# A change to a kernel

A Trainium2 kernel in Tile for eight cores. Each change is traced through the code before it is run; then its result is given, and at the end why.

## The inputs

From the reference program:

~~~python
kernel_name = 'mk_seq_preln_d1_jaxref_r4_85e362'
_drawn_inputs = setup_float32
def setup_float32(seed: int=0):
    np.random.seed(seed)
    _w = jnp.asarray
    def _L0_attn_setup():
        import jax, jax.numpy as jnp
        import numpy as np
        B, S, D, H = (2, 512, 256, 16)
        HD = D // H
        key = jax.random.key(0)
        ks = jax.random.split(key, 5)
        return {'x': jax.random.normal(ks[0], (B, S, D), dtype=jnp.float32), 'qkv_w': jax.random.normal(ks[1], (3 * D, D), dtype=jnp.float32) * (1.0 / np.sqrt(D)), 'qkv_b': jax.random.normal(ks[2], (3 * D,), dtype=jnp.float32) * 0.02, 'proj_w': jax.random.normal(ks[3], (D, D), dtype=jnp.float32) * (1.0 / np.sqrt(D)), 'proj_b': jax.random.normal(ks[4], (D,), dtype=jnp.float32) * 0.02}
    _L0_attn_in = _L0_attn_setup()
    def _L0_ffn_setup():
        import jax, jax.numpy as jnp
        import numpy as np
        FP8_MAX = 448.0
        key = jax.random.key(0)
        k_x, k_w, k_b = jax.random.split(key, 3)
        B, S, IN, OUT = (4, 2048, 256, 256)
        x = jax.random.normal(k_x, (B, S, IN), dtype=jnp.float32)
        w_fp32 = jax.random.normal(k_w, (OUT, IN), dtype=jnp.float32)
        weight_fp8 = w_fp32.astype(jnp.float8_e4m3fn).astype(jnp.float32)
        bias = jax.random.normal(k_b, (OUT,), dtype=jnp.float32)
        input_scale = jnp.ones((1,), dtype=jnp.float32)
        weight_scale = jnp.ones((1,), dtype=jnp.float32)
        return {'x': x, 'weight_fp8': weight_fp8, 'bias': bias, 'input_scale': input_scale, 'weight_scale': weight_scale}
    _L0_ffn_in = _L0_ffn_setup()
    _d = {'L0_attn_x': _L0_attn_in['x'], 'L0_attn_qkv_w': _L0_attn_in['qkv_w'], 'L0_attn_qkv_b': _L0_attn_in['qkv_b'], 'L0_attn_proj_w': _L0_attn_in['proj_w'], 'L0_attn_proj_b': _L0_attn_in['proj_b'], 'L0_ffn_weight_fp8': _L0_ffn_in['weight_fp8'], 'L0_ffn_bias': _L0_ffn_in['bias'], 'L0_ffn_input_scale': _L0_ffn_in['input_scale'], 'L0_ffn_weight_scale': _L0_ffn_in['weight_scale']}
    _x0 = _d['L0_attn_x']
    _d['L0_attn_x'] = jax.random.normal(jax.random.fold_in(jax.random.key(0), 1), (16, 512, 256), dtype=_x0.dtype)
    del _x0
    return _d
def setup_float32(seed=0):
    import zlib
    import numpy as np
    out = dict(_drawn_inputs(seed))
    spreads = {}
    factors = {}
    for name, (base, spread) in spreads.items():
        noise = np.random.default_rng([zlib.crc32(name.encode()), seed]).standard_normal(out[name].shape)
        drawn = base * np.exp(spread * noise) if base else spread * noise
        out[name] = jnp.asarray(drawn.astype(out[name].dtype))
    for name, factor in factors.items():
        out[name] = (out[name] * factor).astype(out[name].dtype)
    return out
def setup_inputs():
    return {k: jnp.asarray(v).astype(jnp.bfloat16) for k, v in setup_float32(0).items()}
~~~

## The kernel

This version passes the check below.

~~~python
from contextlib import ExitStack
import numpy as np
import concourse.bass as bass
from concourse import mybir
from concourse.masks import make_identity
F32 = mybir.dt.float32
I32 = mybir.dt.int32
BF16 = mybir.dt.bfloat16
ALU = mybir.AluOpType
ACTF = mybir.ActivationFunctionType
P = 128
S = 512
D = 256
H = 16
NB = 2
NT = S // P
GROUPS = [list(range(8))]
CHUNKS = [(0, 0, 2), (0, 2, 2), (1, 0, 2), (1, 2, 1), (1, 3, 1)]
WHOLE, TILES, HALVES = [(0, P, 0, 2 * D)], [(0, P, 0, D), (0, P, D, 2 * D)], [(0, P // 2, 0, D), (P // 2, P, 0, D)]
PARTS = [WHOLE, WHOLE, TILES, [(0, P, 0, D)], HALVES]
DOWN = 2.0**-20
LO, HI, FINITE = 1e-37, 1e30, 1e37
def input_shard_spec():
    return {"L0_attn_x": (("core_a", "core_b", "hbm"), None, None)}
def kernel(tc, ins, outs):
    nc = tc.nc
    eng = mybir.EngineType
    with ExitStack() as es:
        const = es.enter_context(tc.sbuf_pool(name="const", bufs=1))
        every = [const.tile([P, 8, nq * D], BF16, name=f"every{c}") for c, (_, _, nq) in enumerate(CHUNKS)]
        heard = const.tile([2, 8, 4], BF16, name="heard")
        pools = {"work": 2, "small": 4, "ptp": 8}
        pools = [es.enter_context(tc.sbuf_pool(name=n, bufs=k)) for n, k in pools.items()]
        pools += [es.enter_context(tc.psum_pool(name=n, bufs=k)) for n, k in (("psS", 3), ("psO", 1), ("psM", 1))]
        def collective():
            return tc.collective(
                replica_groups=GROUPS, shared_outs=[e[:] for e in [*every, heard]], sems=sum(len(p) for p in PARTS) + 1
            )
        with collective() as cc:
            with tc.manual_schedule(engines={eng.PE, eng.Activation, eng.DVE, eng.Pool}):
                verdict, again = body(tc, nc, const, pools, ins, outs[0], every, heard, cc)
        safe = nc.values_load(verdict(), min_val=0, max_val=1)
        with tc.If(safe < 1):
            with collective() as cc:
                again(cc)
def body(tc, nc, const, pools, ins, out, every, heard, cc):
    work, small, ptp, psS, psO, psM = pools
    x_d = ins["L0_attn_x"]
    bt = const.tile([6, P], BF16, name="bt")
    zeros = const.tile([P, S], BF16, name="zeros")
    nc.gpsimd.memset(zeros[:, 0:2], 0.0)
    nc.vector.memset(zeros[:], 0.0)
    x_sb = [const.tile([P, NT, D], BF16, name=f"x{b}") for b in range(NB)]
    wqkv = const.tile([P, 6, D], BF16, name="wqkv")
    wp = const.tile([P, 2, D], BF16, name="wp")
    wf = const.tile([P, 2, D], BF16, name="wf")
    w_d = ins["L0_attn_qkv_w"].rearrange("(c p) d -> p c d", p=P)
    xr = [x_d[b].rearrange("(p t) d -> p t d", p=P) for b in range(NB)]
    qb = ins["L0_attn_qkv_b"]
    nc.sync.dma_start(out=x_sb[0][:, 0:2, :], in_=xr[0][:, 0:2, :])
    nc.scalar.dma_start(out=wqkv[:, 0:4:2, :], in_=w_d[:, 0:4:2, :])
    nc.sync.dma_start(out=x_sb[0][:, 2:4, :], in_=xr[0][:, 2:4, :])
    nc.scalar.dma_start(out=wqkv[:, 1:4:2, :], in_=w_d[:, 1:4:2, :])
    nc.sync.dma_start(out=wqkv[:, 4:6, :], in_=w_d[:, 4:6, :])
    nc.sync.dma_start(out=bt[:], in_=qb.rearrange("(k p) -> k p", p=P))
    nc.sync.dma_start(out=wp[:], in_=ins["L0_attn_proj_w"].rearrange("(c p) d -> p c d", p=P))
    nc.sync.dma_start(out=wf[:], in_=ins["L0_ffn_weight_fp8"].rearrange("(c p) d -> p c d", p=P))
    pb_row = const.tile([1, 2, D], BF16, name="pb_row")
    nc.sync.dma_start(out=pb_row[:, 0, :], in_=ins["L0_attn_proj_b"].rearrange("(o d) -> o d", o=1))
    nc.sync.dma_start(out=pb_row[:, 1, :], in_=ins["L0_ffn_bias"].rearrange("(o d) -> o d", o=1))
    sc_in = const.tile([P, 2], BF16, name="sc_in")
    for i, n in enumerate(("L0_ffn_input_scale", "L0_ffn_weight_scale")):
        nc.sync.dma_start(out=sc_in[:, i : i + 1], in_=ins[n].rearrange("(o d) -> o d", o=1).to_broadcast([P, 1]))
    nc.sync.dma_start(out=x_sb[1][:], in_=xr[1])
    ident = const.tile([P, P], BF16, name="ident")
    make_identity(nc, ident[:])
    mask = const.tile([P, 2], F32, name="mask")
    iota = const.tile([P, 1], I32, name="iota")
    nc.gpsimd.iota(iota[:], pattern=[[0, 1]], base=0, channel_multiplier=1)
    nhalf = const.tile([P, 8], F32, name="nhalf")
    nc.gpsimd.memset(nhalf[:], -0.5)
    ones = const.tile([P, P], BF16, name="ones")
    nc.gpsimd.memset(ones[:], 1.0)
    vaug = [const.tile([P, NT, H, 32], BF16, name=f"vaug{b}") for b in range(NB)]
    wqkT = const.tile([P, 2, 2, D], BF16, name="wqkT")
    wvT = const.tile([P, 2, D], BF16, name="wvT")
    wpT = const.tile([P, 2, D], BF16, name="wpT")
    wfT = const.tile([P, 2, D], BF16, name="wfT")
    qT = [const.tile([P, 4, S], BF16, name=f"qT{b}") for b in range(NB)]
    kT = [const.tile([P, 2, S], BF16, name=f"kT{b}") for b in range(NB)]
    xn = [const.tile([P, NT, D], BF16, name=f"xn{b}") for b in range(NB)]
    xnT = [const.tile([P, 2, S], BF16, name=f"xnT{b}") for b in range(NB)]
    xb = [const.tile([P, NT, D], F32, name=f"xb{b}") for b in range(NB)]
    A = [const.tile([P, NT, D], BF16, name=f"A{b}") for b in range(NB)]
    R = const.tile([P, NB, NT, 4, 4], F32, name="R")
    MV = const.tile([P, NB, NT, 2], F32, name="MV")
    bqk = const.tile([P, 6], F32, name="bqk")
    bqm = const.tile([P, 2, 2], F32, name="bqm")
    bv = const.tile([P, 2], BF16, name="bv")
    bias_bc = const.tile([P, 2, D], F32, name="bias_bc")
    cs = const.tile([P, 1], F32, name="cs")
    cs_abs = const.tile([P, 1], F32, name="cs_abs")
    cs_neg = const.tile([P, 1], F32, name="cs_neg")
    is2 = const.tile([P, 2], F32, name="is2")
    def ps(pool, tag, shape, dt=F32):
        return pool.tile(shape, dt, name=tag, tag=tag)
    def norm_stats(srcs, mv):
        sts = [small.tile([P, 6], F32, name="st") for _ in srcs]
        for st, s in zip(sts, srcs):
            nc.vector.bn_stats(out=st[:], in_=s)
        for i, st in enumerate(sts):
            nc.vector.bn_aggr(out=mv[:, i, :], in_=st[:])
    def rstd(mv, rs, n, e=nc.gpsimd):
        e.tensor_scalar(out=rs, in0=mv[:, :, 1], scalar1=1.0, scalar2=1e-5, op0=ALU.mult, op1=ALU.add)
        nc.gpsimd.tensor_tensor(out=rs, in0=rs, in1=nhalf[:, :n], op=ALU.pow)
    mv0 = [const.tile([P, 2, 2], F32, name=f"mv0_{i}") for i in range(4)]
    rs0 = [const.tile([P, 2], F32, name=f"rs0_{i}") for i in range(4)]
    def ln_stats(b, hf, e=nc.gpsimd):
        i = 2 * b + hf
        norm_stats([x_sb[b][:, 2 * hf + u, :] for u in range(2)], mv0[i])
        rstd(mv0[i], rs0[i][:], 2, e)
    def ln_norm(b, hf):
        i = 2 * b + hf
        for u in range(2):
            nc.vector.tensor_scalar(
                out=xn[b][:, 2 * hf + u, :], in0=x_sb[b][:, 2 * hf + u, :], scalar1=mv0[i][:, u, 0:1],
                scalar2=rs0[i][:, u : u + 1], op0=ALU.subtract, op1=ALU.mult,
            )
    def ln_norm_pool(b, hf):
        i = 2 * b + hf
        nm = const.tile([P, 2], F32, name=f"nm{i}")
        nc.gpsimd.tensor_tensor(out=nm[:], in0=mv0[i][:, :, 0], in1=rs0[i][:], op=ALU.mult)
        nc.gpsimd.tensor_scalar(out=nm[:], in0=nm[:], scalar1=-1.0, scalar2=0.0, op0=ALU.mult, op1=ALU.add)
        for u in range(2):
            nc.gpsimd.tensor_scalar(
                out=xn[b][:, 2 * hf + u, :], in0=x_sb[b][:, 2 * hf + u, :], scalar1=rs0[i][:, u : u + 1],
                scalar2=nm[:, u : u + 1], op0=ALU.mult, op1=ALU.add,
            )
    def ln_T(b, ts, pool, tag):
        pt = ps(pool, tag, [P, 2, len(ts) * P], BF16)
        for u, t in enumerate(ts):
            for k in range(2):
                nc.tensor.transpose(pt[:, k, u * P : (u + 1) * P], xn[b][:, t, k * P : (k + 1) * P], ident[:])
        nc.vector.tensor_copy(xnT[b][:, :, ts[0] * P : (ts[-1] + 1) * P], pt[:])
    def proj_mm(dst, b, w, G, c0, n):
        for k in range(2):
            nc.tensor.matmul(
                dst, lhsT=wqkT[:, k, w, G * P : (G + 1) * P], rhs=xnT[b][:, k, c0 : c0 + n], start=(k == 0),
                stop=(k == 1), skip_group_check=True,
            )
    def q_evac(pq, b, G, par, c0, n):
        nc.vector.tensor_scalar(
            out=qT[b][:, 2 * G + par, c0 : c0 + n], in0=pq, scalar1=mask[:, par : par + 1],
            scalar2=bqm[:, G, par : par + 1], op0=ALU.mult, op1=ALU.add,
        )
    def kproj(b, G, c0, n):
        pk = ps(psM, "m", [P, n])
        proj_mm(pk[:], b, 1, G, c0, n)
        nc.vector.tensor_scalar_add(kT[b][:, G, c0 : c0 + n], pk[:], bqk[:, 2 + G : 3 + G])
    def qproj(b, G, hf):
        pq = ps(psM, "m", [P, D])
        proj_mm(pq[:], b, 0, G, hf * D, D)
        for par in range(2):
            q_evac(pq[:], b, G, par, hf * D, D)
    def vproj(b, hf):
        vproj_evac(b, hf, vproj_mm(b, hf, psM, "m"))
    def vproj_mm(b, hf, pool, tag):
        pv = ps(pool, tag, [P, 2, D])
        for u in range(2):
            for k in range(2):
                t = 2 * hf + u
                nc.tensor.matmul(
                    pv[:, u, :], lhsT=xnT[b][:, k, t * P : (t + 1) * P], rhs=wvT[:, k, :], start=(k == 0),
                    stop=(k == 1), skip_group_check=True,
                )
        return pv
    def vproj_evac(b, hf, pv):
        nc.vector.tensor_copy(
            vaug[b][:, 2 * hf : 2 * hf + 2, :, 0:16], pv[:].rearrange("p t (h i) -> p t h i", i=16)
        )
    def w_T(pt, w, cs_):
        for k in range(2):
            for i, c in enumerate(cs_):
                nc.tensor.transpose(pt[:, k, i, :], w[:, c, k * P : (k + 1) * P], ident[:])
    def wpf_T():
        pt = ps(psM, "m", [P, 2, 2, 2, P], BF16)
        w_T(pt[:, 0], wp, (0, 1))
        w_T(pt[:, 1], wf, (0, 1))
        for i, wT in enumerate((wpT, wfT)):
            nc.vector.tensor_copy(wT[:].rearrange("p k e -> p (k e)"), pt[:, i].rearrange("p k c e -> p (k c e)"))
    rows = const.tile([1, 2, D], BF16, name="rows")
    rhi = const.tile([1, D], F32, name="rhi")
    def bias_rows():
        pv = ps(psM, "m", [1, D])
        for k in range(2):
            nc.tensor.matmul(pv[:], lhsT=bv[:, k : k + 1], rhs=wpT[:, k, :], start=(k == 0), stop=(k == 1))
        nc.vector.tensor_add(rhi[:], pv[:], pb_row[:, 0, :])
        nc.vector.tensor_copy(rows[:, 0, :], rhi[:])
        nc.vector.tensor_sub(rows[:, 1, :], rhi[:], rows[:, 0, :])
    def scales():
        sin32 = const.tile([P, 1], F32, name="sin32")
        nc.vector.tensor_copy(sin32[:], sc_in[:, 0:1])
        nc.vector.tensor_mul(cs[:], sc_in[:, 0:1], sc_in[:, 1:2])
        isneg = const.tile([P, 1], F32, name="isneg")
        nc.vector.tensor_scalar(out=isneg[:], in0=sin32[:], scalar1=0.0, scalar2=-2.0, op0=ALU.is_lt, op1=ALU.mult)
        nc.vector.tensor_scalar_add(isneg[:], isneg[:], 1.0)
        nc.vector.tensor_mul(cs_abs[:], cs[:], isneg[:])
        nc.vector.tensor_scalar_mul(cs_neg[:], cs_abs[:], -1 / DOWN)
        nc.vector.tensor_mul(is2[:, 0:1], sin32[:], sin32[:])
        nc.vector.tensor_scalar_mul(is2[:, 1:2], is2[:, 0:1], 1e-5)
    def bias_all():
        pb = ps(psM, "m", [P, 2, D])
        for i, (lo, hi) in enumerate(((rows[:, 0, :], rows[:, 1, :]), (pb_row[:, 1, :], None))):
            nc.tensor.matmul(pb[:, i, :], lhsT=ones[0:1, :], rhs=lo, start=True, stop=hi is None, skip_group_check=True)
            if hi is not None:
                nc.tensor.matmul(pb[:, i, :], lhsT=ones[0:1, :], rhs=hi, start=False, stop=True, skip_group_check=True)
        nc.vector.tensor_copy(bias_bc[:], pb[:])
        add_bias(0)
    def add_bias(b):
        nc.gpsimd.tensor_tensor(
            out=xb[b][:], in0=x_sb[b][:], in1=bias_bc[:, 0:1, :].to_broadcast([P, NT, D]), op=ALU.add
        )
    rounds = []
    for c, (b, q0, nq) in enumerate(CHUNKS):
        kn = 4 // nq
        for g in range(4):
            for k0 in range(0, NT, kn):
                rounds.append((c, b, q0, nq, g, list(range(k0, k0 + kn))))
    NR = len(rounds)
    s_tiles, p_tiles = {}, {}
    o_tile = [None]
    def scores(r):
        c, b, q0, nq, g, kts = rounds[r]
        ts = [ps(psS, "s", [P, 2, len(kts), nq * P]) for _ in range(2)]
        s_tiles[r] = ts
        for ki, kt in enumerate(kts):
            for j in range(4):
                nc.tensor.matmul(
                    ts[j // 2][:, j % 2, ki, :], lhsT=kT[b][32 * j : 32 * j + 32, g // 2, kt * P : (kt + 1) * P],
                    rhs=qT[b][32 * j : 32 * j + 32, g, q0 * P : (q0 + nq) * P], start=True, stop=True,
                    skip_group_check=True,
                )
    def exps(r):
        p_tiles[r] = []
        for t in s_tiles.pop(r):
            pT = ptp.tile(list(t.shape), BF16, name="pT", tag="pT")
            nc.scalar.activation(pT[:], t[:], ACTF.Exp, scale=0.25)
            p_tiles[r].append(pT)
    def add_zeros(cols):
        o = o_tile[0][:].rearrange("p a g b c -> p (a g b c)")[:, 0 : 2 * P]
        for _ in range(0, cols, 2 * P):
            nc.tensor.matmul(
                o, lhsT=zeros[:, 0:P], rhs=zeros[:, 0 : 2 * P], start=False, stop=False, skip_group_check=True
            )
    after_R = []
    def pv(r, warm_cols=0, js=range(4), meanwhile=None):
        c, b, q0, nq, g, kts = rounds[r]
        ng = 2 if nq == 1 else 1
        if kts[0] == 0 and g % ng == 0 and js[0] == 0:
            o = ps(*((psM, "m") if r == NR - 2 else (psO, "o")), [P, nq, ng, 4, 32])
            o_tile[0] = o
            nc.tensor.matmul(
                o[:].rearrange("p a g b c -> p (a g b c)"), lhsT=zeros[:, 0:P], rhs=zeros[:, 0 : nq * ng * P],
                start=True, stop=False, skip_group_check=True,
            )
        o = o_tile[0]
        add_zeros(warm_cols)
        pts = p_tiles[r]
        for j in js:
            for ki, kt in enumerate(kts):
                for q in range(nq):
                    nc.tensor.matmul(
                        o[:, q, g % ng, j, :], lhsT=pts[j // 2][:, j % 2, ki, q * P : (q + 1) * P],
                        rhs=vaug[b][:, kt, 8 * (g // 2) + 2 * j + g % 2, :], start=False, stop=(kt == NT - 1),
                        skip_group_check=True,
                    )
        if kts[-1] != NT - 1 or g % ng != ng - 1 or js[-1] != 3:
            return
        if ng == 1:
            rr = R[:, b, q0 : q0 + nq, g, :]
            nc.vector.reciprocal(rr, o[:, :, 0, :, 16])
            nc.vector.tensor_tensor(
                out=A[b][:, q0 : q0 + nq, P * (g // 2) : P * (g // 2) + P].rearrange(
                    "p t (j s i) -> p t j s i", s=2, i=16
                )[:, :, :, g % 2, :],
                in0=o[:, :, 0, :, 0:16], in1=rr.unsqueeze(3).to_broadcast([P, nq, 4, 16]), op=ALU.mult,
            )
        else:
            G = g // 2
            rr = R[:, b, q0, 2 * G : 2 * G + 2, :]
            nc.vector.reciprocal(rr, o[:, 0, :, :, 16])
            while after_R:
                after_R.pop()()
            if meanwhile:
                meanwhile()
            nc.vector.tensor_tensor(
                out=A[b][:, q0, P * G : P * G + P].rearrange("p (j s i) -> p s j i", s=2, i=16),
                in0=o[:, 0, :, :, 0:16], in1=rr.unsqueeze(3).to_broadcast([P, 2, 4, 16]), op=ALU.mult,
            )
    def send(cc, c, res, parts=None):
        b, q0, nq = CHUNKS[c]
        dst = out.rearrange("(r b) (p t) d -> b p r t d", b=NB, p=P)[b][:, :, q0 : q0 + nq, :]
        dst = dst.rearrange("p r t d -> p r (t d)")
        first = sum(len(p) for p in PARTS[:c])
        parts = range(len(PARTS[c])) if parts is None else parts
        for i in parts:
            p0, p1, c0, c1 = PARTS[c][i]
            sem = cc.sems[first + i]
            inc = cc.remote_dma_broadcast_einops(
                every[c][p0:p1, :, c0:c1], res[p0:p1, c0:c1], remote_sem=sem, repeat="R p f -> S p R f"
            )
            cc.wait_inc(sem, inc, acquire=[every[c][p0:p1, :, c0:c1]])
        for i in parts:
            p0, p1, c0, c1 = PARTS[c][i]
            nc.sync.dma_start(out=dst[p0:p1, :, c0:c1], in_=every[c][p0:p1, :, c0:c1])
    results = [const.tile([P, nq * D], BF16, name=f"res{c}") for c, (_, _, nq) in enumerate(CHUNKS)]
    flags = const.tile([P, 4], BF16, name="flags")
    nc.gpsimd.memset(flags[:], 1.0)
    def in_range(e, b):
        r = R[:, b].rearrange("p t g j -> p (t g j)")
        lo, hi = (const.tile([P, 64], F32, name=f"{n}{b}") for n in ("lo", "hi"))
        e.tensor_scalar(out=lo[:], in0=r, scalar1=LO, scalar2=1.0, op0=ALU.is_ge, op1=ALU.mult)
        e.tensor_scalar(out=hi[:], in0=r, scalar1=HI, scalar2=1.0, op0=ALU.is_le, op1=ALU.mult)
        e.tensor_tensor(out=lo[:], in0=lo[:], in1=hi[:], op=ALU.mult)
        return lambda: nc.vector.tensor_reduce(
            out=flags[:, b : b + 1], in_=lo[:], axis=mybir.AxisListType.X, op=ALU.min
        )
    def finite(b, n, flag):
        ok = const.tile([P, n], F32, name=f"ok{b}")
        nc.gpsimd.tensor_scalar(
            out=ok[:], in0=MV[:, b, 0:n, 1], scalar1=FINITE, scalar2=1.0, op0=ALU.is_le, op1=ALU.mult
        )
        for t in range(1, n):
            nc.gpsimd.tensor_tensor(out=ok[:, 0:1], in0=ok[:, 0:1], in1=ok[:, t : t + 1], op=ALU.mult)
        nc.gpsimd.tensor_copy(flag, ok[:, 0:1])
    def tell():
        sums = ps(psM, "m", [2, 4])
        nc.tensor.matmul(sums[:], lhsT=ones[:, 0:2], rhs=flags[:], start=True, stop=True)
        told = const.tile([2, 4], BF16, name="told")
        nc.scalar.copy(told[:], sums[:])
        inc = cc.remote_dma_broadcast_einops(heard[:], told[:], remote_sem=cc.sems[-1], repeat="R p f -> S p R f")
        cc.wait_inc(cc.sems[-1], inc, acquire=[heard[:]])
    def verdict():
        least = const.tile([1, 1], F32, name="least")
        nc.vector.tensor_reduce(out=least[:], in_=heard[0:1], axis=mybir.AxisListType.XY, op=ALU.min)
        safe = const.tile([1, 1], I32, name="safe")
        nc.vector.tensor_scalar(out=safe[:], in0=least[:], scalar1=P - 0.5, scalar2=None, op0=ALU.is_ge)
        return safe[:]
    def again(cc):
        for b in range(NB):
            with tc.For_i(0, NT, 1) as t:
                qt = work.tile([P, 4, P], BF16, name="qt")
                at = work.tile([P, D], BF16, name="at")
                nc.vector.tensor_copy(qt[:], qT[b][:, :, bass.ds(t * P, P)])
                for h in range(H):
                    G, i, par = h // 8, h % 8 // 2, h % 2
                    sc = ps(psS, "s", [P, S])
                    rows32 = slice(32 * i, 32 * i + 32)
                    nc.tensor.matmul(
                        sc[:], lhsT=qt[rows32, 2 * G + par, :], rhs=kT[b][rows32, G, :],
                        start=True, stop=True,
                    )
                    top = small.tile([P, 1], F32, name="top")
                    nc.vector.tensor_reduce(out=top[:], in_=sc[:], axis=mybir.AxisListType.X, op=ALU.max)
                    nc.vector.tensor_scalar_mul(top[:], top[:], -0.25)
                    pr = ptp.tile([P, S], BF16, name="pT", tag="pT")
                    nc.scalar.activation(pr[:], sc[:], ACTF.Exp, bias=top[:], scale=0.25)
                    pt = ps(psM, "m", [P, NT, P], BF16)
                    for k in range(NT):
                        nc.tensor.transpose(pt[:, k, :], pr[:, k * P : (k + 1) * P], ident[:])
                    pT = ptp.tile([P, NT, P], BF16, name="pT", tag="pT")
                    nc.vector.tensor_copy(pT[:], pt[:])
                    o = ps(psO, "o", [P, 32])
                    for k in range(NT):
                        nc.tensor.matmul(
                            o[:], lhsT=pT[:, k, :], rhs=vaug[b][:, k, h, :], start=(k == 0), stop=(k == NT - 1)
                        )
                    rr = small.tile([P, 1], F32, name="rr")
                    nc.vector.reciprocal(rr[:], o[:, 16:17])
                    nc.vector.tensor_scalar_mul(at[:, 16 * h : 16 * h + 16], o[:, 0:16], rr[:])
                nc.vector.tensor_copy(A[b][:, bass.ds(t, 1), :], at[:].unsqueeze(1))
        for c in range(len(CHUNKS)):
            for step, _ in post(c, cc, main=False):
                step()
    def post(c, cc=cc, main=True):
        b, q0, nq = CHUNKS[c]
        n = nq * P
        aT = work.tile([P, 2, n], BF16, name=f"aT{nq}")
        x1 = work.tile([P, nq, D], F32, name=f"x1{nq}")
        x1b = work.tile([P, nq, D], F32, name=f"x1b{nq}")
        y = work.tile([P, nq, D], F32, name=f"y{nq}")
        cc_ = work.tile([P, nq, D], F32, name=f"c{nq}")
        xq = work.tile([P, nq, D], BF16, name=f"xq{nq}")
        xqT = work.tile([P, 2, n], BF16, name=f"xqT{nq}")
        res = results[c]
        apart = main and PARTS[c] is TILES
        us = [slice(u, u + 1) for u in range(nq)] if apart else [slice(0, nq)]
        down = nq == 1 and main
        if down:
            ys = const.tile([P, nq, D], F32, name="ys")
            xqTs = [const.tile([P, n], BF16, name=f"xqTs{k}") for k in range(2)]
        def transposes(src, t0):
            pt = ps(psM, "m", [P, 2, n], BF16)
            for u in range(nq):
                for k in range(2):
                    nc.tensor.transpose(pt[:, k, u * P : (u + 1) * P], src[:, t0 + u, k * P : (k + 1) * P], ident[:])
            return pt
        def linear(lT, wT):
            pp = ps(psM, "m", [P, nq, D])
            for u in range(nq):
                for k in range(2):
                    nc.tensor.matmul(
                        pp[:, u, :], lhsT=lT[:, k, u * P : (u + 1) * P], rhs=wT[:, k, :], start=(k == 0),
                        stop=(k == 1), skip_group_check=True,
                    )
            return pp
        def s1():
            pt = transposes(A[b], q0)
            nc.vector.tensor_copy(aT[:], pt[:])
        mv = MV[:, b, q0 : q0 + nq, :]
        rs = small.tile([P, nq], F32, name=f"rs{nq}")
        def s2():
            pp = linear(aT, wpT)
            nc.vector.tensor_add(x1[:], pp[:], xb[b][:, q0 : q0 + nq, :])
        def s2b():
            if apart:
                sts = [small.tile([P, 6], F32, name="st") for _ in range(nq)]
                for u in range(nq):
                    nc.vector.bn_stats(out=sts[u][:], in_=x1[:, u, :])
                nc.vector.bn_aggr(out=mv[:, 0, :], in_=sts[0][:])
                after_R.append(lambda: s2c(sts[1]))
            else:
                norm_stats([x1[:, u, :] for u in range(nq)], mv)
                s2c()
        def s2c(st=None):
            if st is not None:
                nc.vector.bn_aggr(out=mv[:, 1, :], in_=st[:])
            nc.gpsimd.tensor_scalar(
                out=rs[:], in0=mv[:, :, 1], scalar1=is2[:, 0:1], scalar2=is2[:, 1:2], op0=ALU.mult, op1=ALU.add
            )
            nc.gpsimd.tensor_tensor(out=rs[:], in0=rs[:], in1=nhalf[:, :nq], op=ALU.pow)
        def s3():
            for u in range(nq):
                nc.vector.tensor_scalar(
                    out=y[:, u, :], in0=x1[:, u, :], scalar1=mv[:, u, 0:1], scalar2=rs[:, u : u + 1],
                    op0=ALU.subtract, op1=ALU.mult,
                )
        def s3b():
            for u in us:
                nc.vector.tensor_scalar(
                    out=cc_[:, u].bitcast(I32), in0=y[:, u].bitcast(I32), scalar1=0x7F800000, scalar2=0x00400000,
                    op0=ALU.bitwise_and, op1=ALU.bitwise_or,
                )
            if down:
                nc.vector.tensor_scalar_mul(ys[:], y[:], DOWN)
        def s3c():
            for u in [] if down else us[::-1]:
                nc.vector.tensor_scalar(
                    out=cc_[:, u], in0=cc_[:, u], scalar1=1.5 * 2.0**-6, scalar2=2.0**20, op0=ALU.max, op1=ALU.mult
                )
        def s4():
            if down:
                for out, in1, op in ((y, ys, ALU.add), (xq, y, ALU.subtract)):
                    nc.vector.scalar_tensor_tensor(
                        out=out[:], in0=cc_[:], scalar=1.5 * 2.0**-6, in1=in1[:], op0=ALU.max, op1=op
                    )
                return
            for u in range(nq):
                e = nc.gpsimd if u == 1 else nc.vector
                e.tensor_tensor(out=y[:, u, :], in0=y[:, u, :], in1=cc_[:, u, :], op=ALU.add)
                if not apart:
                    s4x(u)
        def s4x(u):
            e = nc.gpsimd if u == 1 else nc.vector
            e.tensor_tensor(out=xq[:, u, :], in0=y[:, u, :], in1=cc_[:, u, :], op=ALU.subtract)
        def s4x_all():
            for u in range(nq):
                s4x(u)
        def s4b():
            nc.gpsimd.tensor_tensor(
                out=x1b[:], in0=x1[:], in1=bias_bc[:, 1:2, :].to_broadcast([P, nq, D]), op=ALU.add
            )
        def s5():
            pt = transposes(xq, 0)
            top = 448.0 * DOWN if down else 448.0
            def clip(out, k):
                nc.vector.tensor_scalar(out=out, in0=pt[:, k], scalar1=top, scalar2=-top, op0=ALU.min, op1=ALU.max)
            if not down:
                return clip(xqT[:], slice(0, 2))
            clip(xqTs[0][:], 0)
            return lambda: clip(xqTs[1][:], 1)
        def s6_idle():
            pp = ps(psO, "o", [P, D])
            for k in range(2):
                nc.tensor.matmul(pp[:], lhsT=xqTs[k][:], rhs=wfT[:, k, :], start=(k == 0), stop=(k == 1))
            scaled = const.tile([P, D], F32, name="scaled")
            nc.scalar.activation(scaled[:], pp[:], ACTF.Copy, scale=cs_neg[:])
            nc.gpsimd.tensor_tensor(out=res[:], in0=scaled[:], in1=x1b[:, 0, :], op=ALU.add)
            send(cc, c, res)
        def s6_tile(u):
            pp = ps(psS, "s", [P, D]) if u else ps(psM, "m", [P, D])
            for k in range(2):
                nc.tensor.matmul(
                    pp[:], lhsT=xqT[:, k, u * P : (u + 1) * P], rhs=wfT[:, k, :], start=(k == 0), stop=(k == 1)
                )
            nc.vector.scalar_tensor_tensor(
                out=res[:, u * D : (u + 1) * D], in0=pp[:], scalar=cs_abs[:], in1=x1b[:, u, :], op0=ALU.mult, op1=ALU.add
            )
            send(cc, c, res, [u])
        def s6():
            if nq == 1 and main:
                return s6_idle()
            pp = linear(xqT, wfT)
            nc.vector.scalar_tensor_tensor(
                out=res[:].rearrange("p (t d) -> p t d", t=nq), in0=pp[:], scalar=cs_abs[:], in1=x1b[:],
                op0=ALU.mult, op1=ALU.add,
            )
            send(cc, c, res)
        last = [(s6, 4 * n)]
        if apart:
            last = [(lambda: s6_tile(0), 2 * n), (lambda: s6_tile(1), 2 * n)]
        return [(s1, 2 * n), (s2, 4 * n), (s2b, 0), (s3, 0), (s3b, 0), (s3c, 0), (s4, 0), *([(s4x_all, 0)] if apart else []), (s4b, 0), (s5, 2 * n), *last]
    def post_last(c, hook_T, hook_mm):
        b, q0, nq = CHUNKS[c]
        aT = work.tile([P, 2, P], BF16, name="aTl")
        x1 = const.tile([P, D], F32, name="x1l")
        x1b = const.tile([P, D], F32, name="x1bl")
        y = const.tile([P, D], F32, name="yl")
        xm = const.tile([P, D], F32, name="xml")
        ys = const.tile([P, D], F32, name="ysl")
        seen = const.tile([1, 1], F32, name="seen")
        c1 = const.tile([P, D], F32, name="cl")
        xq = const.tile([P, D], BF16, name="xql")
        xqT = const.tile([P, 2, P], BF16, name="xqTl")
        res = results[c]
        mv = MV[:, b, q0 : q0 + 1, :]
        sd = small.tile([P, 1], F32, name="sdl")
        pp = ps(psS, "s", [P, D])
        def residual():
            nc.tensor.matmul(pp[:], lhsT=ident[:], rhs=x_sb[b][:, q0, :], start=True, stop=False, skip_group_check=True)
            for i in range(2):
                nc.tensor.matmul(
                    pp[:], lhsT=ones[0:1, :], rhs=rows[:, i, :], start=False, stop=False, skip_group_check=True
                )
        def half_T(k):
            pt = ps(psS, "s", [P, P], BF16)
            nc.tensor.transpose(pt[:], A[b][:, q0, k * P : (k + 1) * P], ident[:])
            return lambda: (nc.scalar.copy if k else nc.vector.tensor_copy)(aT[:, k, :], pt[:])
        def half_mm(k):
            nc.tensor.matmul(
                pp[:], lhsT=aT[:, k, :], rhs=wpT[:, k, :], start=False, stop=(k == 1), skip_group_check=True
            )
        def center(meanwhile):
            nc.vector.tensor_scalar(
                out=xm[:], in0=pp[:], scalar1=mv[:, 0, 0:1], scalar2=DOWN, op0=ALU.subtract, op1=ALU.mult
            )
            nc.vector.reciprocal(sd[:], sd[:])
            meanwhile()
            nc.scalar.activation(ys[:, P:D], xm[:, P:D], ACTF.Copy, scale=sd[:])
        def add_ffn_bias():
            nc.scalar.copy(x1[:], pp[:])
            nc.gpsimd.tensor_tensor(out=x1b[:], in0=x1[:], in1=bias_bc[:, 1, :], op=ALU.add)
        def rest():
            st = small.tile([P, 6], F32, name="st")
            nc.vector.bn_stats(out=st[:], in_=pp[:])
            second = hook_T()
            nc.vector.bn_aggr(out=mv[:, 0, :], in_=st[:])
            second()
            nc.scalar.activation(sd[:], mv[:, 0, 1:2], ACTF.Sqrt, bias=is2[:, 1:2], scale=is2[:, 0:1])
            finite(b, 4, flags[:, 3:4])
            hook_mm(center)
            add_ffn_bias()
            warm(6, psM, "m")
            nc.vector.tensor_scalar(out=y[:], in0=xm[:], scalar1=sd[:], scalar2=1 / DOWN, op0=ALU.mult, op1=ALU.mult)
            nc.vector.tensor_scalar_mul(ys[:, 0:P], xm[:, 0:P], sd[:])
            hs = [slice(0, P), slice(P, D)]
            for h in hs:
                nc.vector.tensor_scalar(
                    out=c1[:, h].bitcast(I32), in0=y[:, h].bitcast(I32), scalar1=0x7F800000, scalar2=0x00400000,
                    op0=ALU.bitwise_and, op1=ALU.bitwise_or,
                )
            for h in hs:
                nc.vector.scalar_tensor_tensor(
                    out=y[:, h], in0=c1[:, h], scalar=1.5 * 2.0**-6, in1=ys[:, h], op0=ALU.max, op1=ALU.add
                )
            for h in hs:
                nc.vector.scalar_tensor_tensor(
                    out=xq[:, h], in0=c1[:, h], scalar=1.5 * 2.0**-6, in1=y[:, h], op0=ALU.max, op1=ALU.subtract
                )
            last_flag[0]()
            for k, h in enumerate(hs):
                pt = ps(psS, "s", [P, P], BF16) if k == 0 else ps(psM, "m", [P, P], BF16)
                nc.tensor.transpose(pt[:], xq[:, h], ident[:])
                nc.vector.tensor_scalar(
                    out=xqT[:, k, :], in0=pt[:], scalar1=448.0 * DOWN, scalar2=-448.0 * DOWN, op0=ALU.min,
                    op1=ALU.max,
                )
            nc.vector.tensor_copy(seen[:], x1b[0:1, 0:1])
            pf = ps(psS, "s", [P, D])
            for k in range(2):
                nc.tensor.matmul(
                    pf[:], lhsT=xqT[:, k, :], rhs=wfT[:, k, :], start=(k == 0), stop=(k == 1), skip_group_check=True
                )
            tell()
            nc.vector.scalar_tensor_tensor(
                out=res[:, 0:D], in0=pf[:], scalar=cs_neg[:], in1=x1b[:], op0=ALU.mult, op1=ALU.add
            )
            send(cc, c, res)
        return residual, half_T, half_mm, rest
    def warm(n, pool=psO, tag="o"):
        w = ps(pool, tag, [P, S])
        for _ in range(n):
            nc.tensor.matmul(w[:], lhsT=zeros[:, 0:P], rhs=zeros[:], start=True, stop=True, skip_group_check=True)
    nc.vector.tensor_scalar(
        out=iota[:], in0=iota[:], scalar1=4, scalar2=1, op0=ALU.logical_shift_right, op1=ALU.bitwise_and
    )
    nc.vector.tensor_copy(mask[:, 1:2], iota[:])
    nc.vector.tensor_scalar(out=mask[:, 0:1], in0=mask[:, 1:2], scalar1=-1.0, scalar2=1.0, op0=ALU.mult, op1=ALU.add)
    warm(3)
    for G in range(2):
        pt = ps(psS, "s", [P, 2, 2, P], BF16)
        w_T(pt, wqkv, (G, 2 + G))
        nc.scalar.copy(wqkT[:, :, :, G * P : (G + 1) * P], pt[:])
    ln_stats(0, 0, e=nc.vector)
    ln_stats(0, 1)
    ln_norm(0, 0)
    for b in range(NB):
        nc.gpsimd.memset(vaug[b][:], 1.0)
    warm(1)
    ln_T(0, (0, 1), psM, "m")
    pbt = ps(psO, "o", [P, 6], BF16)
    nc.tensor.transpose(pbt[:], bt[:], ident[0:6, 0:6])
    nc.scalar.copy(bqk[:], pbt[:])
    nc.scalar.copy(bv[:], pbt[:, 4:6])
    for par in range(2):
        nc.scalar.activation(bqm[:, :, par], pbt[:, 0:2], ACTF.Copy, scale=mask[:, par : par + 1])
    pt = ps(psS, "s", [P, 2, 2, P], BF16)
    w_T(pt, wqkv, (4, 5))
    nc.scalar.copy(wvT[:].rearrange("p k e -> p (k e)"), pt[:].rearrange("p k c e -> p (k c e)"))
    ln_norm(0, 1)
    pk = ps(psS, "s", [P, S])
    pq = ps(psS, "s", [P, S])
    proj_mm(pq[:, 0:D], 0, 0, 0, 0, D)
    proj_mm(pk[:, 0:D], 0, 1, 0, 0, D)
    nc.scalar.activation(kT[0][:, 0, 0:D], pk[:, 0:D], ACTF.Identity, bias=bqk[:, 2:3])
    q_evac(pq[:, 0:D], 0, 0, 0, 0, D)
    ln_T(0, (2, 3), psM, "m")
    scores(0)
    q_evac(pq[:, 0:D], 0, 0, 1, 0, D)
    def f(fn, *args):
        return lambda: fn(*args)
    F = {r: [] for r in range(NR + 1)}
    T = {r: [] for r in range(NR + 1)}
    def add(lst, r, cols, fn, *args):
        lst[r].append((f(fn, *args), cols))
    def place(c, spots):
        for (lst, r), item in zip(spots, post(c)):
            lst[r].append(item)
    pre = {0: [f(kproj, 0, 0, D, D), lambda: vproj_evac(0, 0, vproj_mm(0, 0, psO, "o"))]}
    add(F, 0, 1024, kproj, 0, 1, 0, S)
    add(T, 0, 512, warm, 1)
    add(F, 1, 1024, vproj, 0, 1)
    add(F, 2, 512, qproj, 0, 1, 0)
    add(F, 3, 512, qproj, 0, 0, 1)
    add(F, 4, 512, qproj, 0, 1, 1)
    add(F, 5, 1024, wpf_T)
    add(F, 6, 512, bias_rows)
    add(F, 7, 768, bias_all)
    add(T, 7, 0, scales)
    add(T, 3, 0, ln_stats, 1, 0)
    add(T, 4, 0, ln_norm_pool, 1, 0)
    add(T, 5, 0, ln_stats, 1, 1)
    add(T, 6, 0, ln_norm_pool, 1, 1)
    add(T, 8, 1024, ln_T, 1, (0, 1, 2, 3), psM, "m")
    place(0, [(F, 9), (F, 10), (T, 10), (T, 12), (T, 13), (T, 13), (T, 14), (T, 14), (F, 16), (T, 17)])
    add(F, 11, 1024, kproj, 1, 0, 0, S)
    add(F, 12, 512, qproj, 1, 0, 0)
    add(F, 13, 1024, vproj, 1, 0)
    add(F, 14, 1024, vproj, 1, 1)
    add(F, 15, 1024, kproj, 1, 1, 0, S)
    place(1, [(F, 17), (F, 19), (T, 19), (T, 20), (T, 20), (T, 20), (T, 21), (T, 21), (F, 23), (T, 23)])
    add(T, 17, 0, add_bias, 1)
    add(F, 18, 512, qproj, 1, 1, 0)
    add(F, 20, 512, qproj, 1, 0, 1)
    add(F, 21, 512, qproj, 1, 1, 1)
    place(2, [(F, 25), (T, 25), (T, 25), (T, 26), (T, 26), (F, 28), (F, 29), (F, 29), (T, 26), (T, 29), (F, 30), (T, 30)])
    place(3, [(T, 28), (F, 29), (T, 29), (T, 30), (T, 30), (T, 32), (T, 32), (T, 30), (F, 32), (F, 32)])
    add(F, 29, 0, add_zeros, 768)
    def transpose_3():
        second = F[NR][0][0]()
        warm(1)
        return second
    def product_3(center):
        center(F[NR][1][0])
    last_flag = []
    def start_last():
        F[NR + 1] = post_last(len(CHUNKS) - 1, transpose_3, product_3)
    add(T, 17, 0, lambda: in_range(nc.vector, 0)())
    add(T, 24, 0, finite, 0, 4, flags[:, 2:3])
    add(T, 31, 0, start_last)
    for r in range(NR):
        exps(r)
        for fn in pre.get(r, []):
            fn()
        warm_cols = 1024 - sum(n for _, n in F[r] + T[r]) if 3 <= r < 28 else 0
        if r >= 28 and r != 30:
            pv(r - 1, warm_cols)
        if r + 1 < NR:
            scores(r + 1)
        for fn, _ in F[r]:
            fn()
        if 0 < r < 28 or r == 30:
            pv(r - 1, warm_cols)
        for fn, _ in T[r]:
            fn()
    residual, half_T, half_mm, rest = F[NR + 1]
    root = const.tile([P, 1], F32, name="root")
    nc.scalar.activation(root[:], is2[:, 0:1], ACTF.Sqrt)
    pv(NR - 1, js=range(0, 2))
    pv(NR - 1, js=range(2, 4), meanwhile=lambda: half_T(0)())
    residual()
    half_mm(0)
    last_flag.append(in_range(nc.gpsimd, 1))
    half_T(1)()
    warm(2)
    for fn, _ in T[NR]:
        fn()
    half_mm(1)
    rest()
    return verdict, again
~~~

## The check

Each version is built for the chip and then run in the instruction-level simulator with its race detector on. The run must end, and the outputs must be finite and agree with the reference within bounds. A version can fail by a data race, a semaphore race, a deadlock, NaN or inf, wrong values, a read of memory that it has not written, or a refusal by the build. The simulator fills memory that was never written with NaN and refuses most reads of bytes that still belong to an earlier tile. Tile gives a tile its slot at its first write; tiles of one tag take their slots in the order in which the code first writes them, while other ready work may be reordered; a deadlock over slots is found when the kernel is built.

## Change 1, to the kernel above

~~~diff
--- before.py
+++ after.py
@@ -680,7 +680,7 @@
     add(F, 15, 1024, kproj, 1, 1, 0, S)
     place(1, [(F, 17), (F, 19), (T, 19), (T, 20), (T, 20), (T, 20), (T, 21), (T, 21), (F, 23), (T, 23)])
     add(T, 17, 0, add_bias, 1)
-    add(F, 18, 512, qproj, 1, 1, 0)
+    add(F, 19, 512, qproj, 1, 1, 0)
     add(F, 20, 512, qproj, 1, 0, 1)
     add(F, 21, 512, qproj, 1, 1, 1)
     place(2, [(F, 25), (T, 25), (T, 25), (T, 26), (T, 26), (F, 28), (F, 29), (F, 29), (T, 26), (T, 29), (F, 30), (T, 30)])
~~~

### Trace

1. One hunk. `add(F, 18, 512, qproj, 1, 1, 0)` becomes `add(F, 19, 512, qproj, 1, 1, 0)`. The call uses a `psM` tile of tag "m", reads `xnT[1]` and `wqkT`, and writes `qT[1]`. The column counts of rounds 18 and 19 also feed `warm_cols`. No shape, tag or semaphore is altered.

2. Bytes written by the moved call. `qproj(b, G, hf)` with (1, 1, 0) runs `proj_mm(pq[:], b, 0, G, hf * D, D)` and two calls of `q_evac`. Each writes `qT[b][:, 2 * G + par, c0 : c0 + n]`, which is `qT[1][:, 2, 0:256]` and `qT[1][:, 3, 0:256]`. The other qproj calls for batch 1 are (1,0,0), giving rows 0 and 1, columns 0:256; (1,0,1), giving rows 0 and 1, columns 256:512; and (1,1,1), giving rows 2 and 3, columns 256:512. No other line writes rows 2 and 3 in columns 0:256, and `qT[1]` has no memset.

3. Rounds by number. For `nq` = 2, `kn` = 2, so a chunk has 4 x 2 = 8 rounds. Chunk 0 takes rounds 0 to 7, chunk 1 takes 8 to 15, chunk 2 takes 16 to 23. For `nq` = 1, `kn` = 4, so chunk 3 takes 24 to 27 and chunk 4 takes 28 to 31; `NR` = 32. Chunk 2 is (1, 0, 2): rounds 16 and 17 have g = 0, 18 and 19 have g = 1, 20 and 21 have g = 2, 22 and 23 have g = 3.

4. First reader. `scores(r)` takes `rhs=qT[b][32 * j : 32 * j + 32, g, q0 * P : (q0 + nq) * P]`. For r = 20 that is `qT[1][.., 2, 0:256]`, exactly the row that the moved call writes with par = 0.

5. Is the write traced before that read? The loop body runs `exps(r)`, then `if r + 1 < NR: scores(r + 1)`, and only then `for fn, _ in F[r]: fn()`. Before the change, trip 18 traces scores(19) and then the qproj; trip 19 traces scores(20), so the write stands ahead of it. After the change, trip 19 traces exps(19), scores(20), and then F[19], which holds s2 of chunk 1 followed by the qproj. The read of row 2 is traced before its only write.

6. Could synchronisation still place the write first? Dependencies follow the traced accesses, so the later `q_evac` becomes a write after a read and waits for scores(20). PE is also under `manual_schedule`: the matmuls of scores(20) precede the projection matmuls in PE program order, and the Trainium skill's TensorE page says matmuls start and complete in program order. The evacuation needs those later projection matmuls. The inversion is therefore fixed on every schedule.

7. What do the bytes hold? `qT[1]` comes from `const`, with one buffer and a name of its own. Its first write is qproj(1,0,0) in F[12], rows 0 and 1 only. Row 2 at columns 0:256 was never written, so the simulator's fill, NaN, stands there when scores(20) streams it, and exps(20) would carry it on.

8. Does the fallback hide it? NaN in R for batch 1 fails `is_ge` LO in `in_range`, so `again` could recompute attention from a `qT[1]` that is complete by then. That acts long after the read in round 20 and does not undo an access to unwritten memory.

9. Remaining places. Round 18 now has F and T sums of 0, so `warm_cols` = 1024: four `add_zeros` matmuls onto the tile opened by pv(16), adding zeros. Round 19 sums to 1024 + 512 = 1536, so `warm_cols` = -512 and `range(0, -512, 256)` is empty. Scores(21) is traced in trip 20 and scores(22) in trip 21, both after the write. The "m" tile is allocated and evacuated within qproj, following s2's `tensor_add`, so tag order holds.

10. The weighing: one certain fault, met at scores(20), a matmul operand read before its only writer on any schedule. NaN further on is a consequence of that read. The forecast is a failure through the read of never-written `qT[1][:, 2, 0:256]`.

Verdict before the run: it reads memory that it has not written, or goes out of bounds (chance of passing: 3 in 100).

### Result

The version read memory that it had not written, or went out of bounds.

~~~text
concourse.bass_interp.WorkerFailure: Worker process crashed during simulation: 1 (exit code 1), 2 (exit code 1), 3 (exit code 1), 4 (exit code 1), 5 (exit code 1), 6 (exit code 1), 7 (exit code 1), 8 (exit code 1)
Worker 1 raised RuntimeError: Attempt to read data for sbuf tensor qT1_169 (id: 33) accessed memory that's uninitialized
(The other workers' errors are in this exception's `raised`, and on stderr.)
~~~

## Trying a fix

Step 5 found this fault: the message's `qT1_169` is `qT[1]`, whose row 2 scores(20) reads before the moved `qproj` writes it. A repair must trace the projection ahead of `scores(r + 1)`; `pre[19]` does so and keeps it in round 19, as the change intends.

~~~diff
--- before.py
+++ after.py
@@ -681,5 +681,5 @@
     place(1, [(F, 17), (F, 19), (T, 19), (T, 20), (T, 20), (T, 20), (T, 21), (T, 21), (F, 23), (T, 23)])
     add(T, 17, 0, add_bias, 1)
-    add(F, 19, 512, qproj, 1, 1, 0)
+    pre[19] = [f(qproj, 1, 1, 0)]
     add(F, 20, 512, qproj, 1, 0, 1)
     add(F, 21, 512, qproj, 1, 1, 1)
~~~

Trip 19 now traces exps(19), the projection with both evacuations, then scores(20), so PE waits for the written row. The single "m" slot is free again after s6 of chunk 0 and is released before s2 of chunk 1. Round 19 counts 1024 columns, so `warm_cols` is 0 and its range is empty; round 18 adds four zero products to an open tile. No cycle of waits appears, so little risk remains. Chance of passing: 96 in 100.

The patched version passed the check.

The run confirms that tracing `qproj(1, 1, 0)` ahead of scores(20) cures the fault; it was not run on a chip. The projection stays in trip 19, but gives up its place behind scores(20) in PE order: those matmuls now wait in the same trip for its evacuation with `par` = 0, which writes the row 2 that they read; row 3 is first read by scores(22). `pre` carries no column count, so its 512 columns stay outside `warm_cols`. The printed lines show no other place to mend.

## Why change 1 failed

The rule comes from the code and the check: a read traced ahead of its only write finds bytes nobody wrote. The passing kernel's `add(F, 18, ...)` ran the projection one trip earlier, before that trip's end and so ahead of scores(20), which protected the read.

A chip would be harmed too (not run): PE's matmuls run in program order by the Trainium skill's TensorE page, so leftover SBUF bytes would serve as queries. `again` recomputes only if a range or finite test fails, so finite garbage could pass.

The trace in hindsight. The forecast was right. Step 5 decided it, and it holds: scores(20) is traced before F[19] in trip 19. Step 7's claim, that these bytes were still unwritten when read, is borne out by the result. The simulator stopped at the read, so step 8's fallback was never reached. The message names the tensor, not the instruction. Step 9's -512 for round 19 belongs to the failing version; in the patched version that round gives 1024 - 1024 = 0, and round 18 keeps its four matmuls of 256 columns.

To carry over. When a producer moves to another slot of a software-pipelined loop, find the trip that first reads its bytes, counting prefetches such as `scores(r + 1)` issued before that slot's list, and check that the write is traced first.
